# two cross-attention layers with layer norms, residuals and output projection

A Trainium2 kernel in raw Bass, and a series of changes to it. Each change is traced through the code, then its result is given.

The kernel takes 16 blocks of 512 rows through two cross-attention layers, in rounds -1 to 17 that overlap several blocks; rounds 2 to 13 run in a hardware loop and the others are unrolled. The tensor engine makes scores, transposes and projections in PSUM. The scalar engine takes exponentials and high parts, and the vector engine takes low parts, maxima, statistics and head normalisation. Pool turns statistics into scale and shift columns and does the row-wise additions, while the sync queue loads and stores tiles. Every hand-over between queues is a semaphore count, in the rounds mostly computed from the block, tile and unit, so each wait must match the number of increments issued before it.

## The inputs

The reference program's inputs, by name, type and shape:

~~~text
x: float32 [4, 2048, 512]
ctx_1024: float32 [4, 77, 512]
L0_xattn_Wq: float32 [512, 512]
L0_xattn_Wk: float32 [512, 512]
L0_xattn_Wv: float32 [512, 512]
L0_xattn_gamma_x: float32 [512]
L0_xattn_beta_x: float32 [512]
L0_xattn_gamma_f: float32 [512]
L0_xattn_beta_f: float32 [512]
L1_xattn_W_qkv: float32 [1536, 512]
L1_xattn_b_qkv: float32 [1536]
L1_xattn_W_o: float32 [512, 512]
L1_xattn_b_o: float32 [512]
L1_xattn_ln_gamma: float32 [512]
L1_xattn_ln_beta: float32 [512]
~~~

## The kernel

This version passes the check below. Parts that the changes do not touch are left out, as marked.

~~~python
from contextlib import ExitStack
import numpy as np
import concourse.bass as bass
from concourse import mybir
F32 = mybir.dt.float32
F32R = mybir.dt.float32r
F16 = mybir.dt.float16
ALU = mybir.AluOpType
ACT = mybir.ActivationFunctionType
AX = mybir.AxisListType
P = 128
HI, LO = 0, 1
X0, X1 = 0, 1
class Order:
    def __init__(self, in_round, where, first, steady):
        self.in_round, self.where, self.first, self.steady = in_round, where, first, steady
    def done(self, kind, t, b):
        m = b + self.where[kind, t]
        if isinstance(m, int):
            return sum(len(self.in_round(i)) for i in range(self.first, m)) + self.in_round(m).index((kind, t)) + 1
        n = len(self.in_round(2))
        before = sum(len(self.in_round(i)) for i in range(self.first, 2))
        return m * n + (before - 2 * n + self.in_round(2).index((kind, t)) + 1)
    def before(self, kind, t, b):
        n = self.done(kind, t, b) - 1
        return None if isinstance(n, int) and n == 0 else n
def build(nc, x, ctx_in, ctxT_in, wq0, wk0, wv0, gx, bx, gf, bf, w1T, bq1, bk1, bv1, woT, bo, lng, lnb, out):
    B, T, D = x.shape
    C = ctx_in.shape[1]
    H = 16
    HD = D // H
    KC = D // P
    TILES = 4
    ROWS = TILES * P
    BLOCKS = B * T // ROWS
    PER_BATCH = T // ROWS
    UNITS = 2 * TILES
    GH = P // HD
    GK = GH * C
    UK = 2 * GK
    CH = -(-UK // P)
    UP = CH * P
    VW = HD + 1
    EPS = 1e-5
    SCALE = 1.0 / float(np.sqrt(np.float32(HD)))
    BC = B * C
    spans = []
    slot = 0
    for j in range(CH):
        a, b = P * j // C, min(-(-min(P * (j + 1), UK) // C), UK // C)
        spans.append((a, b, slot))
        slot += b - a
    SLOTS = slot
    RENEWALS = GH + 1
    plan = {(0, 0): ("cT2", "wo1"), (0, 1): ("xT3", "wo2"), (0, 2): ("cT3", "qb0"), (0, 3): (None, "wo3"),
            (0, 4): (None, "qb1"), (0, 5): (None, "qb2"), (0, 6): (None, "qb3"), (0, 7): ("zT0", "zT1"),
            (1, 0): ("zT2", "zT3"), (1, 1): (None, "qa0"), (1, 2): (None, "qa1"), (1, 3): ("cT0", "qa2"),
            (1, 4): (None, "wo0"), (1, 5): ("cT1", "qa3"), (1, 6): ("xT0", "xT1"), (1, 7): ("xT2", None)}
    where = {(kind, t): {"zT": -1, "qa": -1, "xT": t // 3, "qb": 1, "cT": 1 + t // 2, "wo": 1 + (t + 2) // 3}[kind]
             for kind in ("zT", "qa", "xT", "qb", "cT", "wo") for t in range(4)}
    FIRST, STEADY = -1, BLOCKS - 2
    def exists(b):
        return not isinstance(b, int) or 0 <= b < BLOCKS
    def item_at(m, layer, u, place):
        name = plan[layer, u][place]
        if name is None:
            return None
        kind, t = name[:-1], int(name[-1])
        b = m - where[kind, t]
        return (kind, t, b) if exists(b) else None
    def items_of_round(m):
        found = [item_at(m, layer, u, place) for layer in range(2) for u in range(UNITS) for place in range(2)]
        return [i[:2] for i in found if i]
    MISC = Order(items_of_round, where, FIRST, STEADY)
    SPLIT = Order(lambda m: [i for i in items_of_round(m) if i[0] != "wo"], where, FIRST, STEADY)
    def step_before(m, layer, u):
        return (m, layer, u - 1) if u else (m, 0, UNITS - 1) if layer else (m - 1, 1, UNITS - 1)
    def in_turned(kind, t, b):
        return isinstance(b, int) and (kind, t, b) in [("qa", 1, 0), ("qa", 3, 0), ("qa", 1, 1), ("qa", 3, 1)] + [
            ("wo", 2, BLOCKS - 2), ("wo", 3, BLOCKS - 2), ("qb", 2, BLOCKS - 1), ("wo", 2, BLOCKS - 1)]
    def last_in_bank(m, layer, u):
        turned_bank = in_turned(*item_at(m, layer, u, 1))
        while not isinstance(m, int) or m >= FIRST:
            m, layer, u = step_before(m, layer, u)
            if turned_bank and unit_at(m, layer, u):
                return None, unit_at(m, layer, u)
            item = item_at(m, layer, u, 1)
            if item and in_turned(*item) == turned_bank:
                return item, None
        return None, None
    def unit(layer, b, u):
        if layer == 0:
            return u + 1 if isinstance(b, int) and b == 0 else b * (2 * UNITS) + (u + 1 - UNITS)
        return b * (2 * UNITS) + (u + 1 + (UNITS if isinstance(b, int) and b == BLOCKS - 1 else 2 * UNITS))
    def unit_at(m, layer, u):
        if u < 0:
            at = (1, m - 2, u + UNITS) if layer == 0 else (0, m, u + UNITS)
        elif u < UNITS:
            at = (layer, m - layer, u)
        else:
            at = (1, m - 1, u - UNITS) if layer == 0 else (0, m + 1, u - UNITS)
        return at if exists(at[1]) else None
    def is_int(n, top):
        return isinstance(n, int) and n <= top
    ctx = ExitStack()
    with ctx:
        def sb(name, shape, dt=F32):
            return ctx.enter_context(nc.sbuf_tensor(name, shape, dt))
        def sem(name):
            return ctx.enter_context(nc.semaphore(name))
        scores = ctx.enter_context(nc.psum_tensor("scores", [P, 2, 2, 512], F32))
        turned = ctx.enter_context(nc.psum_tensor("turned", [P, 2, 512], F32))
        heads_out = ctx.enter_context(nc.psum_tensor("heads_out", [P, 512], F32))
        misc = ctx.enter_context(nc.psum_tensor("misc", [P, 512], F32))
# ... lines 115 to 119 left out
        k_all = [sb(f"k_all{l}", [P, B, 2, H // GH, C], F16) for l in range(2)]
        v_all = [sb(f"v_all{l}", [P, B, 2, 2 * SLOTS, VW], F16) for l in range(2)]
        k_now = [sb(f"k_now{l}", [P, 2, H // GH, GK], F16) for l in range(2)]
        v_now = [sb(f"v_now{l}", [P, 2, 2 * SLOTS, VW], F16) for l in range(2)]
        cols = sb("cols", [P, 10, KC])
        GX, BX, GF, BF, BQ, BK, BQ0, BKS, ZERO = range(9)
# ... lines 126 to 208 left out
        RAW = (0, 1, 0, 1, 0, 1, 1)
# ... lines 210 to 220 left out
        def wview(w):
            return w.rearrange("(k p) n -> p k n", p=P)
# ... lines 223 to 225 left out
        LAYERS = (1, 0)
        def key_bank(g):
            return scores[:, g // 2, g % 2, :]
        def value_bank(b):
            return (turned[:, 0, :], turned[:, 1, :], heads_out[:], misc[:])[b]
        def vnow(l, i, half, s, n):
            return v_now[l][:, i, half * SLOTS + s:half * SLOTS + s + n, :]
        block = ctx.enter_context(nc.Block())
# ... lines 234 to 238 left out
        def bank_of(kind, t, b):
            u = next((u for (_, u), (at_a, _) in plan.items() if at_a == f"{kind}{t}"), None)
            if u is not None:
                return scores[:, (u + 1) % 2, 0, :]
            return turned[:, 1, :] if in_turned(kind, t, b) else misc[:]
        @block.sync
        def _(sp):
            def raw(n):
                earlier = [i for i in range(n) if RAW[i] == RAW[n]]
                if earlier:
                    sp.wait_ge(s_wlow, earlier[-1] + 1)
                sp.dma_start(w_raw[RAW[n]][:], jobs[n][0]).then_inc(s_wraw[RAW[n]], 16)
# ... lines 251 to 261 left out
            def place(q):
                sp.wait_ge(s_vhigh, B * (q + 1))
                sp.wait_ge(s_vlow, B * (q + 1))
                v = v_all[LAYERS[q]][:].rearrange("p b i (half s) v -> p (b i) half s v", half=2)
                src = vst.rearrange("p i (half h) v -> p i half h v", half=2)
                for h, s, a, b, p0 in places:
                    sp.dma_start(v[p0:p0 + b - a, :, :, s, :], src[a:b, :, :, h, :]).then_inc(s_place, 16)
# ... lines 269 to 275 left out
            def load(b, t):
                if not exists(b):
                    return
                src = x_v[b * TILES + t] if isinstance(b, int) else x_v[bass.ds(b * TILES + t, 1)].squeeze(0)
                blocks = b * 16
                sp.wait_ge(s_xin[t], blocks)
                sp.wait_ge(s_z[t], blocks)
                sp.dma_start(xnew[:, t, :], src).then_inc(s_x[t], 16)
            def keep(b, t):
                if not exists(b):
                    return
                if exists(b - 1):
                    sp.wait_ge(s_x1, (b - 1) * TILES + (t + 1))
                else:
                    sp.wait_ge(s_cz, B)
                    sp.wait_ge(s_x[t], 16)
                sp.dma_start(xin[:, t, :], xnew[:, t, :]).then_inc(s_xin[t], 16)
            def store(b, t):
                if not exists(b):
                    return
                dst = out_v[b * TILES + t] if isinstance(b, int) else out_v[bass.ds(b * TILES + t, 1)].squeeze(0)
                sp.wait_ge(s_fin, b * (2 * TILES) + 2 * (t + 1))
                sp.dma_start(dst, zc[:, t, :]).then_inc(s_stored[t], 16)
            def round_(m):
                store(m - 2, 0)
                keep(m + 1, 0)
                store(m - 2, 1)
                store(m - 2, 2)
                load(m + 2, 0)
                keep(m + 1, 1)
                store(m - 2, 3)
                load(m + 2, 1)
                keep(m + 1, 2)
                load(m + 2, 2)
                keep(m + 1, 3)
                load(m + 2, 3)
# ... lines 312 to 319 left out
            for t in range(TILES):
                sp.wait_ge(s_stored[t], 16 * BLOCKS)
        @block.gpsimd
        def _(pool):
# ... lines 324 to 331 left out
            def norm_steps(mean, var, r, sh, signal, before):
                n, w = var.shape
                pool.tensor_tensor(r, var, eps[0:n, 0:w], ALU.add).then_inc(signal, 1)
                pool.wait_ge(signal, before + 1)
                pool.tensor_tensor(r, r, minus_half[0:n, 0:w], ALU.pow).then_inc(signal, 1)
                pool.wait_ge(signal, before + 2)
                pool.tensor_tensor(sh, mean, r, ALU.mult).then_inc(signal, 1)
                pool.wait_ge(signal, before + 3)
                pool.tensor_tensor(sh, zero[0:n, 0:w], sh, ALU.subtract).then_inc(signal, 1)
            pool.wait_ge(s_cstat, 2 * B)
            norm_steps(mv[0:C, :, 0], mv[0:C, :, 1], rstd[0:C, :], shift[0:C, :], s_crs, 0)
# ... lines 343 to 345 left out
            ones_at = vst[0:C, :, :, HD].rearrange("p (b i) h -> p b i h", i=2)
            pool.memset(ones_at[:, :, HI, :], 1.0).then_inc(s_clear, 1)
            pool.memset(ones_at[:, :, LO, :], 0.0).then_inc(s_clear, 1)
            pool.wait_ge(s_fsplit, 4)
            for i in range(2):
                pool.memset(prob[i][:, UK:UP], 0.0).then_inc(s_clear, 1)
            def norm_columns(stats, r, sh, t, signal, before):
                norm_steps(stats[:, t, 0:1], stats[:, t, 1:2], r[:, t:t + 1], sh[:, t:t + 1], signal, before)
            def x_columns(b, t):
                if exists(b):
                    pool.wait_ge(s_stat, b * (2 * TILES) + 2 * (t + 1))
                    norm_columns(mv, rstd, shift, t, s_rs, b * (4 * TILES) + 4 * t)
            def last_columns(b, t):
                if exists(b):
                    pool.wait_ge(s_stat2, b * (2 * TILES) + 2 * (t + 1))
                    norm_columns(mv2, rstd2, shift2, t, s_rs2, b * (4 * TILES) + 4 * t)
            def add_x(b, t):
                if exists(b):
                    pool.wait_ge(s_xin[t], b * 16 + 16)
                    pool.wait_ge(s_norm, unit(0, b, 2 * t + 1))
                    pool.tensor_tensor(x1[:, t, :], x1[:, t, :], xin[:, t, :], ALU.add).then_inc(s_x1, 1)
            def bias_x1(b, t):
                if not exists(b):
                    return
                if isinstance(b, int) and b == 0:
                    pool.wait_ge(s_rows, 16 * 4)
                    pool.wait_ge(s_wlow, len(jobs))
                pool.wait_ge(s_x1, b * TILES + (t + 1))
                if exists(b - 1):
                    pool.wait_ge(s_low, MISC.done("wo", t, b - 1))
                pool.tensor_tensor(x1b[:, t, :], x1[:, t, :], rows_bc[:, 0, :], ALU.add).then_inc(s_x1b, 1)
            def finish(b, t):
                if not exists(b):
                    return
                n = b * (2 * TILES) + 2 * t
                r = zc[:, t, :]
                pool.wait_ge(s_applied, b * TILES + (t + 1))
                pool.tensor_tensor(r, r, rows_bc[:, 1, :], ALU.mult).then_inc(s_fin, 1)
                pool.wait_ge(s_fin, n + 1)
                pool.tensor_tensor(r, r, rows_bc[:, 2, :], ALU.add).then_inc(s_fin, 1)
            def round_(m):
                if is_int(m, 0):
                    for t in range(3):
                        x_columns(m + 1, t)
                bias_x1(m - 1, 1)
                bias_x1(m - 1, 2)
                last_columns(m - 2, 1)
                add_x(m, 0)
                last_columns(m - 2, 2)
                finish(m - 2, 1)
                bias_x1(m - 1, 3)
                last_columns(m - 2, 3)
                finish(m - 2, 2)
                add_x(m, 1)
                x_columns(m + 1, 3)
                finish(m - 2, 3)
                add_x(m, 2)
                add_x(m, 3)
                if not is_int(m, -1):
                    for t in range(3):
                        x_columns(m + 2, t)
                bias_x1(m, 0)
                last_columns(m - 1, 0)
                finish(m - 1, 0)
            for m in range(FIRST, 2):
                round_(m)
            with pool.Fori(2, STEADY) as m:
                round_(m)
            for m in range(STEADY, BLOCKS + 2):
                round_(m)
        def project(pe, dst, w, act, g, midway=lambda: None):
            n = 0
            for k in range(KC):
                if k == KC // 2:
                    midway()
                for a, b in ((HI, HI), (HI, LO), (LO, HI)):
                    mm = pe.matmul(dst, w[a][:, k, g * P:(g + 1) * P], act[b][:, k, :],
                                   start=(n == 0), stop=(n == 3 * KC - 1))
                    n += 1
            return mm
        @block.tensor
        def _(pe):
            pe.wait_ge(s_id, 2)
            for q, l in enumerate(LAYERS):
                pe.wait_ge(s_fsplit, 2 * (q + 1))
                pe.wait_ge(s_wlow, 2 * q + 1)
# ... lines 432 to 443 left out
                for b in range(B):
# ... lines 445 to 449 left out
                    for k in range(KC):
                        for i, j in ((HI, HI), (HI, LO), (LO, HI)):
                            mm = pe.matmul(value_bank(b)[0:C, :], fT[l][i][:, k, b * C:(b + 1) * C], wv[j][:, k, :],
                                           start=(n == 0), stop=(n == 3 * KC - 1))
                            n += 1
                    mm.then_inc(s_kvmade, 1)
            pe.wait_ge(s_kfull, 2 * KC)
            def query_bias(g):
                if g == 0:
                    pe.wait_ge(s_cols, 16 * 6)
                    pe.wait_ge(s_wraw[0], 16 * 3)
                for k in range(KC):
                    mm = pe.matmul(key_bank(1)[:, g:g + 1], w_raw[0][:, k, g * P:(g + 1) * P], cols[:, BX, k:k + 1],
                                   start=(k == 0), stop=(k == KC - 1))
                mm.then_inc(s_bias0, 1)
            turned_from = {"zT": zc, "xT": x1, "cT": zc}
            projections = {"qa": (w_q0, xT), "qb": (w_q1, xT)}
            def do_misc(m, layer, u, place, midway=lambda: None):
                item = item_at(m, layer, u, place)
                if item is None or item[0] in turned_from:
                    midway()
                if item is None:
                    return
                kind, t, b = item
                bank = bank_of(kind, t, b)
                if place == 1:
                    last, unit_before = last_in_bank(m, layer, u)
                    if last:
                        pe.wait_ge(s_low, MISC.done(*last))
                    elif unit_before:
                        pe.wait_ge(s_plow, 2 * unit(*unit_before))
                    elif isinstance(m, int) and m == -1:
                        pe.wait_ge(s_vfull, 2 * B)
                elif unit_at(m, layer, u + 1):
                    pe.wait_ge(s_sub, unit(*unit_at(m, layer, u + 1)))
                made_from = {("qa", 0): ("zT", 3), ("qb", 0): ("xT", 3)}
                if kind == "wo":
                    pe.wait_ge(s_low, MISC.done("cT", t, b))
                elif kind == "qa" and isinstance(b, int) and b == 0 and t == 0:
                    pe.wait_ge(s_wlow, 5)
                if (kind, t) in made_from:
                    pe.wait_ge(s_low, MISC.done(*made_from[kind, t], b))
                if kind in turned_from:
                    src = turned_from[kind]
                    if kind == "zT":
                        pe.wait_ge(s_z[t], b * 16 + 16)
                    elif kind == "xT":
                        pe.wait_ge(s_x1, b * TILES + (t + 1))
                    else:
                        pe.wait_ge(s_norm, unit(1, b, 2 * t + 1))
                    for k in range(KC):
                        mm = pe.transpose(bank[:, k * P:(k + 1) * P], src[:, t, k * P:(k + 1) * P], ident[:])
                elif kind in projections:
                    if isinstance(b, int) and b == 0 and t == 0 and kind == "qb":
                        pe.wait_ge(s_wlow, 6)
                    w, act = projections[kind]
                    mm = project(pe, bank, w, act, t, midway)
                else:
                    if isinstance(b, int) and b == 0 and t == 0:
                        pe.wait_ge(s_wlow, 7)
                    n = 0
                    for k in range(KC):
                        if k == KC // 2:
                            midway()
                        for i, j in ((HI, HI), (HI, LO), (LO, HI)):
                            mm = pe.matmul(bank, cT[i][:, k, t * P:(t + 1) * P], w_o[j][:, k, :],
                                           start=(n == 0), stop=(n == 3 * KC - 1))
                            n += 1
                mm.then_inc(s_misc, 1)
            def make_scores(layer, b, u, in_bank):
                t, half = u // 2, u % 2
                n = unit(layer, b, u)
                if u < 2:
                    pe.wait_ge(s_low, MISC.done("qb" if layer else "qa", 2 * u + 1, b))
                    if u == 0:
                        pe.wait_ge(s_kv[layer], b * RENEWALS + GH)
                if not is_int(n, 2):
                    pe.wait_ge(s_sub, n - 2)
                q = qT[layer]
                if in_bank:
                    pe.wait_ge(s_low, MISC.done(*in_bank))
                for g in range(2):
                    for r, (i, j) in enumerate(((HI, HI), (HI, LO), (LO, HI))):
                        mm = pe.matmul(scores[:, half, g, 0:GK], q[i][:, 2 * half + g, t * P:(t + 1) * P],
                                       k_now[layer][:, j, 2 * half + g, :], start=(r == 0), stop=(r == 2))
                mm.then_inc(s_scores, 1)
            def turn_prob(layer, b, u):
                n = unit(layer, b, u)
                pe.wait_ge(s_exp, n)
                if not is_int(n, 1):
                    pe.wait_ge(s_plow, 2 * n - 2)
                for c in range(CH):
                    mm = pe.transpose(turned[:, c // 3, c % 3 * P:(c % 3 + 1) * P],
                                      prob[u % 2][:, c * P:(c + 1) * P], ident[:])
                    if c in (2, CH - 1):
                        mm.then_inc(s_turned, 1)
            def weigh_values(layer, b, u):
# ... lines 547 to 553 left out
                for c, (h0, h1, s) in enumerate(spans):
                    if c in (0, 3):
                        pe.wait_ge(s_plow, 2 * n - (1 if c == 0 else 0))
                    for i, j in ((HI, HI), (HI, LO), (LO, HI)):
                        mm = pe.matmul(y[:, h0 * VW:h1 * VW], pt[i][u % 2][:, c * P:(c + 1) * P],
                                       vnow(layer, j, half, s, h1 - h0),
                                       start=(c == 0 and i == HI and j == HI),
                                       stop=(c == CH - 1 and i == LO), skip_group_check=True)
                mm.then_inc(s_pv, 1)
            def round_(m):
                for layer in range(2):
                    for u in range(UNITS):
                        now, last, after_next = (unit_at(m, layer, u + i) for i in (0, -1, 2))
                        if now:
                            turn_prob(*now)
                        if last:
                            weigh_values(*last)
                        if after_next:
                            make_scores(*after_next, item_at(*step_before(m, layer, u), 0))
                        do_misc(m, layer, u, 1, midway=lambda: do_misc(m, layer, u, 0))
                        if isinstance(m, int) and m == -1 and (layer, u) in ((0, 7), (1, 0)):
                            query_bias(2 * layer)
                            query_bias(2 * layer + 1)
# ... lines 577 to 583 left out
        def high_low(kind, t, b, i):
            if kind in targets:
                return targets[kind][i][:, :, t * P:(t + 1) * P], bank_of(kind, t, b).rearrange("p (k r) -> p k r", k=KC)
            return qT[0 if kind == "qa" else 1][i][:, t, :], bank_of(kind, t, b)
        bias_col = {"qa": BQ0, "qb": BQ}
        @block.scalar
        def _(act):
# ... lines 591 to 603 left out
            def key_high(q, g):
                act.wait_ge(s_kfull, KC * q + g + 1)
                act.activation(k_all[LAYERS[q]][:, :, HI, g, :], kf[g % 2].rearrange("p (b c) -> p b c", b=B),
                               ACT.Copy).then_inc(s_khigh, 1)
            def value_high(q, b):
                act.wait_ge(s_vfull, B * q + b + 1)
                if q and not b:
                    act.wait_ge(s_place, 16 * len(places))
                act.activation(vst[0:C, 2 * b + HI, :, 0:HD], vf[b % 2][0:C, :].rearrange("p (h d) -> p h d", h=H),
                               ACT.Copy).then_inc(s_vhigh, 1)
# ... lines 614 to 630 left out
            def take_high(item):
                if item is None or item[0] == "wo":
                    return
                kind, t, b = item
                act.wait_ge(s_misc, MISC.done(kind, t, b))
                if kind == "qa" and isinstance(b, int) and b == 0 and t == 0:
                    act.wait_ge(s_bq0, 1)
                dst, src = high_low(kind, t, b, HI)
                if kind in bias_col:
                    act.activation(dst, src, ACT.Identity, bias=cols[:, bias_col[kind], t:t + 1]).then_inc(s_high, 1)
                else:
                    act.activation(dst, src, ACT.Copy).then_inc(s_high, 1)
# ... lines 643 to 654 left out
            def apply_last(b, t):
                if not exists(b):
                    return
                act.wait_ge(s_rs2, b * (4 * TILES) + 4 * (t + 1))
                act.activation(zc[:, t, :], zc[:, t, :], ACT.Identity, bias=shift2[:, t:t + 1],
                               scale=rstd2[:, t:t + 1]).then_inc(s_applied, 1)
            def renew_kv(layer, b, part):
                if not exists(b):
                    return
# ... lines 664 to 669 left out
                elif part == 0:
                    act.wait_ge(s_scores, unit(layer, b - 1, UNITS - 1))
                elif part == GH:
                    act.wait_ge(s_pv, unit(layer, b - 1, UNITS - 1))
                a = k_all[layer] if part < GH else v_all[layer]
                src = a[:, n] if isinstance(n, int) else a[:, bass.ds(n, 1)].squeeze(1)
# ... lines 676 to 681 left out
            def exponent(layer, b, u):
                act.wait_ge(s_sub, unit(layer, b, u))
                p = prob[u % 2][:, 0:UK]
                act.activation(p, p, ACT.Exp).then_inc(s_exp, 1)
            def prob_high(layer, b, u):
                for part, (a, z) in enumerate(((0, 3 * P), (3 * P, UP))):
                    act.wait_ge(s_turned, 2 * unit(layer, b, u) - 1 + part)
                    act.activation(probT[HI][u % 2][:, a:z], turned[:, part, 0:z - a], ACT.Copy).then_inc(s_phigh, 1)
            def round_(m):
                for layer in range(2):
                    for u in range(UNITS):
                        now, ahead = (unit_at(m, layer, u + i) for i in (0, 1))
                        take_high(item_at(*step_before(m, layer, u), 1))
                        if now:
                            prob_high(*now)
                        if ahead:
                            exponent(*ahead)
                        early = (layer, u) in ((0, 7), (1, 0), (1, 6), (1, 7))
                        if early:
                            take_high(item_at(m, layer, u, 0))
                        if layer == 0 and u in (3, 4, 5):
                            apply_last(m - 2, u - 2)
                        if layer == 0 and u in (5, 6):
                            normalise(m + 1, u - 5)
                        if layer == 0 and u == 6:
                            normalise(m + 1, 2)
                        if layer == 0 and u == 7:
                            normalise(m + 1, 3)
                        if layer == 1 and u == 6:
                            apply_last(m - 1, 0)
                        if layer == 0:
                            for part in {0: (0,), 1: (1, 2), 2: (3,), 4: (4,)}.get(u, ()):
                                renew_kv(1, m - 1, part)
                        else:
                            for part in {0: (0,), 1: (1,), 2: (2, 3), 4: (4,)}.get(u, ()):
                                renew_kv(0, m + 1, part)
                        if not early:
                            take_high(item_at(m, layer, u, 0))
                        if layer == 1 and isinstance(m, int) and m == 0 and u in (0, 3):
                            weights_high(5 if u == 0 else 6)
            for m in range(FIRST, 2):
                round_(m)
            with act.Fori(2, STEADY) as m:
                round_(m)
            for m in range(STEADY, BLOCKS + 2):
                round_(m)
        @block.vector
        def _(dve):
# ... lines 730 to 734 left out
            def split_context(q):
                high, low = fT[LAYERS[q]]
                dve.tensor_copy(high, fnT).then_inc(s_fsplit, 1)
                dve.wait_ge(s_fsplit, 2 * q + 1)
                dve.tensor_tensor(low, fnT, high.bitcast(F32), ALU.subtract).then_inc(s_fsplit, 1)
            def weights_low(n):
                _, scale, (high, low) = jobs[n]
                raw = w_raw[RAW[n]]
                dve.wait_ge(s_whigh, n + 1)
                if scale is None:
                    dve.tensor_tensor(low[:], raw[:], high[:].bitcast(F32), ALU.subtract).then_inc(s_wlow, 1)
                    return
                for k in range(KC):
                    ins = dve.scalar_tensor_tensor(low[:, k, :], raw[:, k, :], cols[:, scale, k:k + 1],
                                                   high[:, k, :].bitcast(F32), ALU.mult, ALU.subtract)
                ins.then_inc(s_wlow, 1)
            def key_full(q, g):
                n = KC * q + g + 1
                dve.wait_ge(s_kvmade, 2 * KC * q + g + 1)
                if n > 2:
                    dve.wait_ge(s_klow, n - 2)
                dve.tensor_scalar(kf[g % 2], key_bank(g)[:, 0:BC], SCALE, cols[:, BKS if LAYERS[q] else ZERO, g:g + 1],
                                  ALU.mult, ALU.add).then_inc(s_kfull, 1)
            def key_low(q, g):
                n = KC * q + g + 1
                dve.wait_ge(s_kfull, n)
                dve.wait_ge(s_khigh, n)
                k = k_all[LAYERS[q]]
                dve.tensor_tensor(k[:, :, LO, g, :], kf[g % 2].rearrange("p (b c) -> p b c", b=B), k[:, :, HI, g, :],
                                  ALU.subtract).then_inc(s_klow, 1)
            def value_full(q, b):
                n = B * q + b + 1
                dve.wait_ge(s_kvmade, 2 * KC * q + KC + b + 1)
                if n > 2:
                    dve.wait_ge(s_vlow, n - 2)
                if LAYERS[q]:
                    dve.wait_ge(s_rows, 16)
                    dve.tensor_tensor(vf[b % 2][0:C, :], value_bank(b)[0:C, :], bv_bc[0:C, :],
                                      ALU.add).then_inc(s_vfull, 1)
                else:
                    dve.tensor_copy(vf[b % 2][0:C, :], value_bank(b)[0:C, :]).then_inc(s_vfull, 1)
            def value_low(q, b):
                n = B * q + b + 1
                dve.wait_ge(s_vfull, n)
                dve.wait_ge(s_vhigh, n)
                dve.tensor_tensor(vst[0:C, 2 * b + LO, :, 0:HD], vf[b % 2][0:C, :].rearrange("p (h d) -> p h d", h=H),
                                  vst[0:C, 2 * b + HI, :, 0:HD], ALU.subtract).then_inc(s_vlow, 1)
            def split_all(q, full, low):
                full(q, 0)
                for i in range(1, 4):
                    full(q, i)
                    low(q, i - 1)
                low(q, 3)
            def x_stats(b, t):
                dve.wait_ge(s_x[t], b * 16 + 16)
                if exists(b - 1):
                    dve.wait_ge(s_z[t], b * 16)
                elif t == 0:
                    dve.wait_ge(s_cz, B)
                dve.bn_stats(stat[:, t, :], xnew[:, t, :]).then_inc(s_stat, 1)
            def x_aggr(b, t):
                dve.wait_ge(s_stat, b * (2 * TILES) + (2 * t + 1))
                dve.memset(idle_dve[:], 0.0)
                dve.bn_aggr(mv[:, t, :], stat[:, t, :]).then_inc(s_stat, 1)
            dve.wait_ge(s_ctxT, 16)
            split_context(0)
            dve.wait_ge(s_cols, 16 * 6)
            dve.tensor_scalar(cols[:, BKS, :], cols[:, BK, :], SCALE, None, ALU.mult).then_inc(s_bks, 1)
            dve.memset(cols[:, ZERO, :], 0.0).then_inc(s_bks, 1)
            dve.wait_ge(s_bks, 2)
            weights_low(0)
            weights_low(1)
            for t in range(TILES):
                x_stats(0, t)
                x_aggr(0, t)
            dve.wait_ge(s_fsplit, 2)
            for k in range(KC):
                dve.wait_ge(s_cturn, k + 1)
                dve.tensor_scalar(fnT[:, k, :], value_bank(k)[:, 0:BC], cols[:, GF, k:k + 1], cols[:, BF, k:k + 1],
                                  ALU.mult, ALU.add).then_inc(s_fn, 1)
            split_all(0, key_full, key_low)
            dve.wait_ge(s_fn, KC)
            split_context(1)
            weights_low(2)
            split_all(0, value_full, value_low)
            weights_low(3)
            split_all(1, key_full, key_low)
            weights_low(4)
            split_all(1, value_full, value_low)
            def take_low(item):
                if item is None:
                    return
                kind, t, b = item
                if kind == "wo":
                    dve.wait_ge(s_misc, MISC.done(kind, t, b))
                    dve.wait_ge(s_x1b, b * TILES + (t + 1))
                    dve.tensor_tensor(zc[:, t, :], bank_of(kind, t, b), x1b[:, t, :], ALU.add).then_inc(s_low, 1)
                    return
                dve.wait_ge(s_high, SPLIT.done(kind, t, b))
                dst, src = high_low(kind, t, b, LO)
                high, _ = high_low(kind, t, b, HI)
                if kind in bias_col:
                    dve.scalar_tensor_tensor(dst, src, cols[:, bias_col[kind], t:t + 1], high, ALU.add,
                                             ALU.subtract).then_inc(s_low, 1)
                else:
                    dve.tensor_tensor(dst, src, high.bitcast(F32), ALU.subtract).then_inc(s_low, 1)
            def last_stats(b, t):
                dve.wait_ge(s_low, MISC.done("wo", t, b))
                dve.bn_stats(stat2[:, t, :], zc[:, t, :]).then_inc(s_stat2, 1)
            def last_aggr(b, t):
                dve.wait_ge(s_stat2, b * (2 * TILES) + (2 * t + 1))
                dve.memset(idle_dve[:], 0.0)
                dve.bn_aggr(mv2[:, t, :], stat2[:, t, :]).then_inc(s_stat2, 1)
            def seen_scores(u):
                return scores[:, u % 2, :, 0:GK].rearrange("p g (h c) -> p g h c", c=C), \
                    top[:, u % 2, :].rearrange("p (g h) -> p g h", g=2)
            def find_top(layer, b, u):
                s, mx = seen_scores(u)
                dve.wait_ge(s_scores, unit(layer, b, u))
                dve.tensor_reduce(mx, s, AX.X, ALU.max).then_inc(s_top, 1)
            def subtract_top(layer, b, u):
                n = unit(layer, b, u)
                s, mx = seen_scores(u)
                dve.wait_ge(s_top, n)
                if not is_int(n, 2):
                    dve.wait_ge(s_turned, 2 * n - 4)
                dve.tensor_tensor(prob[u % 2][:, 0:UK].rearrange("p (g h c) -> p g h c", g=2, c=C), s,
                                  mx.unsqueeze(3).to_broadcast([P, 2, GH, C]),
                                  ALU.subtract).then_inc(s_sub, 1)
            def prob_low(layer, b, u, part):
                a, z = ((0, 3 * P), (3 * P, UP))[part]
                dve.wait_ge(s_phigh, 2 * unit(layer, b, u) - 1 + part)
                dve.tensor_tensor(probT[LO][u % 2][:, a:z], turned[:, part, 0:z - a], probT[HI][u % 2][:, a:z],
                                  ALU.subtract).then_inc(s_plow, 1)
            y = heads_out[:, 0:8 * VW].rearrange("p (h v) -> p h v", v=VW)
            def invert(layer, b, u):
                dve.wait_ge(s_pv, unit(layer, b, u))
                dve.reciprocal(rden[:, u % 2, :], y[:, :, HD]).then_inc(s_rden, 1)
            def norm_heads(layer, b, u):
                t, half = u // 2, u % 2
                dve.wait_ge(s_rden, unit(layer, b, u))
                to = (x1, zc)[layer][:, t, half * (D // 2):(half + 1) * (D // 2)]
                if layer == 0 and exists(b - 1):
                    dve.wait_ge(s_x1b, (b - 1) * TILES + (t + 1))
                if layer == 1:
                    if exists(b + 2):
                        dve.wait_ge(s_misc, MISC.done("zT", t, b + 2))
                    else:
                        dve.wait_ge(s_stored[t], 16 * b)
                dve.tensor_tensor(to.rearrange("p (h d) -> p h d", d=HD), y[:, :, 0:HD],
                                  rden[:, u % 2, :].unsqueeze(2).to_broadcast([P, 8, HD]),
                                  ALU.mult).then_inc(s_norm, 1)
            def stats_at(m, layer, u):
                if isinstance(m, int) and m == 0 and layer == 0 and u < 3:
                    return x_stats, x_aggr, 1, u
                if layer == 0 and u in (2, 3, 4):
                    at = last_stats, last_aggr, m - 2, u - 1
                elif layer == 0 and u == 5:
                    at = x_stats, x_aggr, m + 1, 3
                elif layer == 1 and u in (1, 2, 4):
                    at = x_stats, x_aggr, m + 2, {1: 0, 2: 1, 4: 2}[u]
                elif layer == 1 and u == 5:
                    at = last_stats, last_aggr, m - 1, 0
                else:
                    return None
                if not exists(at[2]) or is_int(m, -1):
                    return None
                return at
            def round_(m):
                for layer in range(2):
                    for u in range(UNITS):
                        now, last, ahead = (unit_at(m, layer, u + i) for i in (0, -1, 1))
                        if ahead:
                            find_top(*ahead)
                        take_low(item_at(*step_before(m, layer, u), 0))
                        take_low(item_at(*step_before(m, layer, u), 1))
                        if ahead:
                            subtract_top(*ahead)
                        if now:
                            prob_low(*now, 0)
                        if last:
                            invert(*last)
                        if now:
                            prob_low(*now, 1)
                        stats = stats_at(m, layer, u)
                        if stats:
                            first_part, second_part, b, t = stats
                            first_part(b, t)
                        if last:
                            norm_heads(*last)
                        if stats:
                            second_part(b, t)
                        if isinstance(m, int) and m == -1 and layer == 1 and u == 0:
                            dve.wait_ge(s_bias0, KC)
                            dve.tensor_copy(cols[:, BQ0, :], key_bank(1)[:, 0:KC]).then_inc(s_bq0, 1)
                            dve.wait_ge(s_bq0, 1)
                        if layer == 1 and isinstance(m, int) and m == 0 and u in (0, 3):
                            weights_low(5 if u == 0 else 6)
            for m in range(FIRST, 2):
                round_(m)
            with dve.Fori(2, STEADY) as m:
                round_(m)
            for m in range(STEADY, BLOCKS + 2):
                round_(m)
_OUT = ((4, 2048, 512), "float32")
def kernel(x, ctx_1024, L0_xattn_Wq, L0_xattn_Wk, L0_xattn_Wv, L0_xattn_gamma_x, L0_xattn_beta_x,
           L0_xattn_gamma_f, L0_xattn_beta_f, L1_xattn_W_qkv, L1_xattn_b_qkv, L1_xattn_W_o, L1_xattn_b_o,
           L1_xattn_ln_gamma, L1_xattn_ln_beta):
    import concourse.bacc as bacc
    from concourse.bass_utils import run_bass_kernel_spmd
    def column(v):
        return np.ascontiguousarray(np.asarray(v).reshape(4, 128).T)
# ... lines 947 to 961 left out
    args = [nc.dram_tensor(n, a.shape, mybir.dt.from_np(a.dtype), kind="ExternalInput").ap()
            for n, a in arrays.items()]
    out = nc.dram_tensor("result", _OUT[0], F32, kind="ExternalOutput").ap()
# ... lines 965 to 967 left out
~~~

## The check

Each version is built for the chip and then run in the instruction-level simulator with its race detector on. The run must end, and the outputs must be finite and agree with the reference within bounds. A version can fail by a data race (a PSUM bank conflict among them), a semaphore race, a deadlock, NaN or inf, wrong values, a read of memory that it has not written, or a refusal by the build. The simulator fills memory that was never written with NaN and refuses most reads of bytes that still belong to an earlier tile.

## Change 1, to the kernel above

~~~diff
--- before.py
+++ after.py
@@ -786,13 +786,14 @@
                     low(q, i - 1)
                 low(q, 3)
             def x_stats(b, t):
+                if not exists(b):
+                    return
                 dve.wait_ge(s_x[t], b * 16 + 16)
                 if exists(b - 1):
                     dve.wait_ge(s_z[t], b * 16)
                 elif t == 0:
                     dve.wait_ge(s_cz, B)
                 dve.bn_stats(stat[:, t, :], xnew[:, t, :]).then_inc(s_stat, 1)
-            def x_aggr(b, t):
                 dve.wait_ge(s_stat, b * (2 * TILES) + (2 * t + 1))
                 dve.memset(idle_dve[:], 0.0)
                 dve.bn_aggr(mv[:, t, :], stat[:, t, :]).then_inc(s_stat, 1)
@@ -806,7 +807,6 @@
             weights_low(1)
             for t in range(TILES):
                 x_stats(0, t)
-                x_aggr(0, t)
             dve.wait_ge(s_fsplit, 2)
             for k in range(KC):
                 dve.wait_ge(s_cturn, k + 1)
@@ -839,9 +839,10 @@
                 else:
                     dve.tensor_tensor(dst, src, high.bitcast(F32), ALU.subtract).then_inc(s_low, 1)
             def last_stats(b, t):
+                if not exists(b):
+                    return
                 dve.wait_ge(s_low, MISC.done("wo", t, b))
                 dve.bn_stats(stat2[:, t, :], zc[:, t, :]).then_inc(s_stat2, 1)
-            def last_aggr(b, t):
                 dve.wait_ge(s_stat2, b * (2 * TILES) + (2 * t + 1))
                 dve.memset(idle_dve[:], 0.0)
                 dve.bn_aggr(mv2[:, t, :], stat2[:, t, :]).then_inc(s_stat2, 1)
@@ -861,18 +862,18 @@
                 dve.tensor_tensor(prob[u % 2][:, 0:UK].rearrange("p (g h c) -> p g h c", g=2, c=C), s,
                                   mx.unsqueeze(3).to_broadcast([P, 2, GH, C]),
                                   ALU.subtract).then_inc(s_sub, 1)
-            def prob_low(layer, b, u, part):
-                a, z = ((0, 3 * P), (3 * P, UP))[part]
-                dve.wait_ge(s_phigh, 2 * unit(layer, b, u) - 1 + part)
-                dve.tensor_tensor(probT[LO][u % 2][:, a:z], turned[:, part, 0:z - a], probT[HI][u % 2][:, a:z],
-                                  ALU.subtract).then_inc(s_plow, 1)
-            y = heads_out[:, 0:8 * VW].rearrange("p (h v) -> p h v", v=VW)
-            def invert(layer, b, u):
-                dve.wait_ge(s_pv, unit(layer, b, u))
+            def prob_low(layer, b, u):
+                for part, (a, z) in enumerate(((0, 3 * P), (3 * P, UP))):
+                    dve.wait_ge(s_phigh, 2 * unit(layer, b, u) - 1 + part)
+                    dve.tensor_tensor(probT[LO][u % 2][:, a:z], turned[:, part, 0:z - a], probT[HI][u % 2][:, a:z],
+                                      ALU.subtract).then_inc(s_plow, 1)
+            def norm_heads(layer, b, u):
+                n = unit(layer, b, u)
+                t, half = u // 2, u % 2
+                y = heads_out[:, 0:8 * VW].rearrange("p (h v) -> p h v", v=VW)
+                dve.wait_ge(s_pv, n)
                 dve.reciprocal(rden[:, u % 2, :], y[:, :, HD]).then_inc(s_rden, 1)
-            def norm_heads(layer, b, u):
-                t, half = u // 2, u % 2
-                dve.wait_ge(s_rden, unit(layer, b, u))
+                dve.wait_ge(s_rden, n)
                 to = (x1, zc)[layer][:, t, half * (D // 2):(half + 1) * (D // 2)]
                 if layer == 0 and exists(b - 1):
                     dve.wait_ge(s_x1b, (b - 1) * TILES + (t + 1))
@@ -884,22 +885,6 @@
                 dve.tensor_tensor(to.rearrange("p (h d) -> p h d", d=HD), y[:, :, 0:HD],
                                   rden[:, u % 2, :].unsqueeze(2).to_broadcast([P, 8, HD]),
                                   ALU.mult).then_inc(s_norm, 1)
-            def stats_at(m, layer, u):
-                if isinstance(m, int) and m == 0 and layer == 0 and u < 3:
-                    return x_stats, x_aggr, 1, u
-                if layer == 0 and u in (2, 3, 4):
-                    at = last_stats, last_aggr, m - 2, u - 1
-                elif layer == 0 and u == 5:
-                    at = x_stats, x_aggr, m + 1, 3
-                elif layer == 1 and u in (1, 2, 4):
-                    at = x_stats, x_aggr, m + 2, {1: 0, 2: 1, 4: 2}[u]
-                elif layer == 1 and u == 5:
-                    at = last_stats, last_aggr, m - 1, 0
-                else:
-                    return None
-                if not exists(at[2]) or is_int(m, -1):
-                    return None
-                return at
             def round_(m):
                 for layer in range(2):
                     for u in range(UNITS):
@@ -911,23 +896,23 @@
                         if ahead:
                             subtract_top(*ahead)
                         if now:
-                            prob_low(*now, 0)
-                        if last:
-                            invert(*last)
-                        if now:
-                            prob_low(*now, 1)
-                        stats = stats_at(m, layer, u)
-                        if stats:
-                            first_part, second_part, b, t = stats
-                            first_part(b, t)
+                            prob_low(*now)
                         if last:
                             norm_heads(*last)
-                        if stats:
-                            second_part(b, t)
+                        if layer == 0 and u in (2, 3, 4):
+                            last_stats(m - 2, u - 1)
+                        if isinstance(m, int) and m == 0 and layer == 0 and u < 3:
+                            x_stats(1, u)
+                        if layer == 0 and u == 5 and not is_int(m, -1):
+                            x_stats(m + 1, 3)
                         if isinstance(m, int) and m == -1 and layer == 1 and u == 0:
                             dve.wait_ge(s_bias0, KC)
                             dve.tensor_copy(cols[:, BQ0, :], key_bank(1)[:, 0:KC]).then_inc(s_bq0, 1)
                             dve.wait_ge(s_bq0, 1)
+                        if layer == 1 and u in (1, 2, 4) and not is_int(m, -1):
+                            x_stats(m + 2, {1: 0, 2: 1, 4: 2}[u])
+                        if layer == 1 and u == 5:
+                            last_stats(m - 1, 0)
                         if layer == 1 and isinstance(m, int) and m == 0 and u in (0, 3):
                             weights_low(5 if u == 0 else 6)
             for m in range(FIRST, 2):
~~~

The change folds `x_aggr`, `last_aggr` and `invert` into `x_stats`, `last_stats` and `norm_heads`, makes `prob_low` one two-part call, and replaces `stats_at` with inline calls. Two things are to be checked: whether the new order of waits on `s_phigh`, `s_pv` and `s_rden` can always be satisfied, and whether the inline calls issue the same blocks and tiles, keeping `s_stat` and `s_stat2` in step.

For unit n, `prob_low` waits for `s_phigh` at 2n - 1 and 2n. `prob_high` issues both parts back to back behind two `s_turned` increments, and `turn_prob(*now)` issues those ahead of `weigh_values(*last)`. Neither part needs `s_pv`, so both can precede that wait. `s_rden` is raised by the `reciprocal` just above its wait. Statistics of layer 0 steps 2 to 5 follow `norm_heads` of tiles 0 to 2, whose `s_x1b` counts come from `bias_x1(m - 1, 0)` to `bias_x1(m - 1, 2)`; pool issues these ahead of the round's `last_columns`, so no circle forms. In layer 1 `norm_heads` waits for a `zT` transpose or a store, and neither needs a statistic later than layer 0 step 5 of that round.

The opening brings `s_stat` to 8. Round 0 adds block 1's tiles 0 to 2, then tile 3 at step 5. Layer 1 steps 1, 2 and 4 name tiles 0 to 2 of block m + 2, and the next round's layer 0 step 5 names its tile 3. `last_stats` runs tile 0 at layer 1 step 5 and tiles 1 to 3 in the next round. Each call adds two in tile order, so each wait names the statistic just issued. `exists` drops absent blocks, and `not is_int(m, -1)` drops round -1.

Verdict: it passes the check.

Result: the version passed the check.

## Change 2, on top of change 1

~~~diff
--- before.py
+++ after.py
@@ -397,7 +397,8 @@
                 last_columns(m - 2, 3)
                 finish(m - 2, 2)
                 add_x(m, 1)
-                x_columns(m + 1, 3)
+                if not is_int(m, 0):
+                    x_columns(m + 1, 3)
                 finish(m - 2, 3)
                 add_x(m, 2)
                 add_x(m, 3)
@@ -462,6 +463,8 @@
                     mm = pe.matmul(key_bank(1)[:, g:g + 1], w_raw[0][:, k, g * P:(g + 1) * P], cols[:, BX, k:k + 1],
                                    start=(k == 0), stop=(k == KC - 1))
                 mm.then_inc(s_bias0, 1)
+            for g in range(KC):
+                query_bias(g)
             turned_from = {"zT": zc, "xT": x1, "cT": zc}
             projections = {"qa": (w_q0, xT), "qb": (w_q1, xT)}
             def do_misc(m, layer, u, place, midway=lambda: None):
~~~

The change skips `x_columns(m + 1, 3)` in pool rounds with m at most 0 and adds a tensor-engine loop calling `query_bias` for every g before the rounds. Two things are to be checked: whether `s_rs`, `rstd` and `shift` receive tile 3's update for blocks 0 and 1, and whether the `s_bias0` wait orders the copy from `key_bank(1)` against every `query_bias` write.

`norm_columns` adds four to `s_rs` per tile. With the call skipped at m = -1, pool's round -1 handles tiles 0 to 2 of block 0 and leaves `s_rs` at 12. Column 3 of `rstd` and `shift` gets no block 0 values, and normalising tile 3 needs them. `zT3` and `load(1, 3)` wait for that tile through `s_z[3]` at 16.

The added loop raises `s_bias0` to 4 early, so the wait for `KC` does not cover the four calls `round_` still makes on `key_bank(1)`. That second fault leaves the copy unordered against them. The copy follows `take_low` of `zT1`, whose `take_high` stands behind `normalise(0, 3)`, so it is not reached.

Pool is in `x_columns(1, 0)`, waiting for `s_stat` at 10 against the opening's 8. The next increments lie in the vector engine's round 0, behind the stalled `take_low`; that waits for the scalar engine, which waits for pool's skipped columns. Passing `s_stat` would not free pool: `before` is 16, so one step makes `s_rs` 13 and `pool.wait_ge(signal, before + 1)` asks for 17.

Verdict: it deadlocks.

Result: the version deadlocked.

~~~text
DeadlockException: Deadlock detected!
simulate(): machine quiescent with 19 timeline(s) still parked — deadlock:
  core 0 I-1281: parked on SemWait { wait: SyncWait { sync_type: semaphore, id: 115, ant_name: Some("low_taken"), wait_mode: sem_ge_imm, wait_value: Some(2), wait_reg: None }, receive_overhead_ns: 12 }
  core 0 I-130: parked on SemWait { wait: SyncWait { sync_type: semaphore, id: 132, ant_name: Some("z_made3"), wait_mode: sem_ge_imm, wait_value: Some(16), wait_reg: None }, receive_overhead_ns: 0 }
  core 0 I-377: parked on SemWait { wait: SyncWait { sync_type: semaphore, id: 128, ant_name: Some("stats_made"), wait_mode: sem_ge_imm, wait_value: Some(10), wait_reg: None }, receive_overhead_ns: 35 }
[cut]
~~~

## Change 3, on top of change 1

~~~diff
--- before.py
+++ after.py
@@ -786,8 +786,6 @@
                     low(q, i - 1)
                 low(q, 3)
             def x_stats(b, t):
-                if not exists(b):
-                    return
                 dve.wait_ge(s_x[t], b * 16 + 16)
                 if exists(b - 1):
                     dve.wait_ge(s_z[t], b * 16)
~~~

The change removes the early return for blocks outside the valid range from `x_stats`, so every call issues its waits, `bn_stats` and `bn_aggr`. Two things are to be checked: whether every `x_stats` call made from `round_`, including those in the last rounds, names a block that exists, and whether `load` raises `s_x[t]` to the awaited `b * 16 + 16` for each such call.

`round_` calls `x_stats(m + 2, ...)` at layer 1 steps 1, 2 and 4 and `x_stats(m + 1, 3)` at layer 0 step 5, guarded only by `not is_int(m, -1)`. `BLOCKS` is 16 and the unrolled tail runs m from 14 to 17. At m = 14, layer 1 step 1, the call is `x_stats(16, 0)`. Blocks end at 15, so it names a block that does not exist.

With the return gone, that call issues `dve.wait_ge(s_x[t], b * 16 + 16)` with b = 16, a wait for 272. `load` adds 16 to `s_x[t]` per block, so block 15 ends at 256. Sync's `load(16, 0)` in round 14 returns at `if not exists(b)` and starts no transfer. The count stays 16 short.

The vector queue is strict FIFO by the Trainium skill's PSUM page, so the later `subtract_top` and `last_stats(13, 0)` are never issued. The scalar engine's next `exponent` waits for that `s_sub`. Pool's `bias_x1(14, 0)` waits for the `s_low` count of block 13's `wo0`, which the vector engine would take at layer 1 step 5, so the `finish(13, 0)` behind it never runs, and sync's `store(13, 0)` waits for `s_fin` at 106. Every queue is parked.

Verdict: it deadlocks.

Result: the version deadlocked.

~~~text
DeadlockException: Deadlock detected!
simulate(): machine quiescent with 48 timeline(s) still parked — deadlock:
  core 0 I-299: parked on SemWait { wait: SyncWait { sync_type: semaphore, id: 137, ant_name: Some("result_steps"), wait_mode: sem_ge_imm, wait_value: Some(106), wait_reg: None }, receive_overhead_ns: 0 }
  core 0 I-3928: parked on DeviceAcquire { device: Engine { engine: PE, component: WAIT_STAGE }, role: OTHER, parts: DeviceParts { mask: 65535, mode: 0 } }
  core 0 I-3928: parked on SemWait { wait: SyncWait { sync_type: semaphore, id: 115, ant_name: Some("low_taken"), wait_mode: sem_ge_imm, wait_value: Some(341), wait_reg: None }, receive_overhead_ns: 29 }
  core 0 I-3929: parked on DeviceAcquire { device: Engine { engine: PE, component: WAIT_STAGE }, role: OTHER, parts: DeviceParts { mask: 65535, mode: 0 } }
[cut]
~~~
